# Rearranged use of the PSUM banks by the edge-attribute transposes, the G3 products and the output projection in the graph-attention loop

A Trainium2 kernel in raw Bass, reviewed for correctness before it was run.

## The reference

~~~python
import numpy as np
import jax
import jax.numpy as jnp
def _softmax(x, axis=-1):
    return jax.nn.softmax(x, axis=axis)
def _gelu(x):
    return jax.nn.gelu(x, approximate=True)
def _silu(x):
    return jax.nn.silu(x)
def _sigmoid(x):
    return jax.nn.sigmoid(x)
def _layernorm(x, axis=-1, eps=1e-05):
    m = jnp.mean(x, axis=axis, keepdims=True)
    v = jnp.var(x, axis=axis, keepdims=True)
    return (x - m) / jnp.sqrt(v + eps)
def _scatter_add(tgt, idx, src, axis=0):
    return tgt.at[idx].add(src)
def _segment_sum(src, seg, n):
    return jax.ops.segment_sum(src, seg, n)
kernel_name = 'mk_gnn_ffn_d1_gnn_r8_17f448'
def setup_inputs(seed: int=0):
    np.random.seed(seed)
    _w = jnp.asarray
    def _rec_inputs():
        import jax
        import jax.numpy as jnp
        _gk = jax.random.key(seed)
        x = -0.0003713 + 1 * jax.random.normal(jax.random.fold_in(_gk, 1), (6250, 256), jnp.float32)
        _s = jax.random.randint(jax.random.fold_in(_gk, 2), (100000,), 0, 6250, jnp.int32)
        _d = jax.random.randint(jax.random.fold_in(_gk, 3), (100000,), 0, 6250, jnp.int32)
        _loop = jnp.arange(6250, dtype=jnp.int32)
        src = jnp.concatenate([_s, _d, _loop])
        dst = jnp.concatenate([_d, _s, _loop])
        _o = jnp.argsort(dst, stable=True)
        src = src[_o]
        dst = dst[_o]
        edge_attr_64 = 0.000189758 + 1.00013 * jax.random.normal(jax.random.fold_in(_gk, 11), (206250, 64), jnp.float32)
        return (x, src, dst, edge_attr_64)
    x, src, dst, edge_attr_64 = _rec_inputs()
    def _L0_gnn_setup():
        import jax, jax.numpy as jnp
        import numpy as np
        N, E, HID, HEADS, EDIM = (6250, 100000, 256, 8, 64)
        C = HID // HEADS
        def _layernorm(x, g, b, eps=1e-05):
            mu = jnp.mean(x, axis=-1, keepdims=True)
            var = jnp.var(x, axis=-1, keepdims=True)
            return (x - mu) * jax.lax.rsqrt(var + eps) * g + b
        def _transformer_conv(x, edge_index, edge_attr, Wq, bq, Wk, bk, Wv, bv, We, Wskip, bskip, Wbeta):
            n = x.shape[0]
            src, dst = (edge_index[0], edge_index[1])
            q = (x @ Wq.T + bq).reshape(n, HEADS, C)
            k = (x @ Wk.T + bk).reshape(n, HEADS, C)
            v = (x @ Wv.T + bv).reshape(n, HEADS, C)
            e = (edge_attr @ We.T).reshape(-1, HEADS, C)
            k_e = k[src] + e
            v_e = v[src] + e
            alpha = jnp.sum(q[dst] * k_e, axis=-1) / np.sqrt(C)
            amax = jax.ops.segment_max(alpha, dst, num_segments=n)
            amax = jnp.where(jnp.isfinite(amax), amax, 0.0)
            ex = jnp.exp(alpha - amax[dst])
            denom = jax.ops.segment_sum(ex, dst, num_segments=n)
            alpha = ex / (denom[dst] + 1e-16)
            out = jax.ops.segment_sum(v_e * alpha[..., None], dst, num_segments=n)
            out = out.reshape(n, HEADS * C)
            x_r = x @ Wskip.T + bskip
            beta = jax.nn.sigmoid(jnp.concatenate([out, x_r, out - x_r], axis=-1) @ Wbeta.T)
            return beta * x_r + (1.0 - beta) * out
        key = jax.random.key(seed)
        ks = jax.random.split(key, 20)
        s_in = 1.0 / np.sqrt(HID)
        s_e = 1.0 / np.sqrt(EDIM)
        s_ff = 1.0 / np.sqrt(4 * HID)
        s_b = 1.0 / np.sqrt(3 * HID)
        return {'x': jax.random.normal(ks[0], (N, HID), jnp.float32), 'edge_index': jax.random.randint(ks[1], (2, E), 0, N, jnp.int32), 'edge_attr': jax.random.normal(ks[2], (E, EDIM), jnp.float32), 'Wq': jax.random.uniform(ks[3], (HID, HID), jnp.float32, -s_in, s_in), 'bq': jnp.zeros((HID,), jnp.float32), 'Wk': jax.random.uniform(ks[4], (HID, HID), jnp.float32, -s_in, s_in), 'bk': jnp.zeros((HID,), jnp.float32), 'Wv': jax.random.uniform(ks[5], (HID, HID), jnp.float32, -s_in, s_in), 'bv': jnp.zeros((HID,), jnp.float32), 'We': jax.random.uniform(ks[6], (HID, EDIM), jnp.float32, -s_e, s_e), 'Wskip': jax.random.uniform(ks[7], (HID, HID), jnp.float32, -s_in, s_in), 'bskip': jnp.zeros((HID,), jnp.float32), 'Wbeta': jax.random.uniform(ks[8], (1, 3 * HID), jnp.float32, -s_b, s_b), 'ln1_g': jnp.ones((HID,), jnp.float32), 'ln1_b': jnp.zeros((HID,), jnp.float32), 'ln2_g': jnp.ones((HID,), jnp.float32), 'ln2_b': jnp.zeros((HID,), jnp.float32), 'W1': jax.random.uniform(ks[9], (4 * HID, HID), jnp.float32, -s_in, s_in), 'b1': jnp.zeros((4 * HID,), jnp.float32), 'W2': jax.random.uniform(ks[10], (HID, 4 * HID), jnp.float32, -s_ff, s_ff), 'b2': jnp.zeros((HID,), jnp.float32)}
    _L0_gnn_all = _L0_gnn_setup()
    _L0_gnn_in = {k: v for k, v in _L0_gnn_all.items() if k in ('Wq', 'bq', 'Wk', 'bk', 'Wv', 'bv', 'We', 'Wskip', 'bskip', 'Wbeta', 'ln1_g', 'ln1_b', 'ln2_g', 'ln2_b', 'W1', 'b1', 'W2', 'b2')}
    del _L0_gnn_all
    def _L0_ffn_setup():
        import jax, jax.numpy as jnp
        import numpy as np
        B, A = (512, 8)
        IN, OUT = (256, 256)
        SH1, SH2 = (256, 128)
        EH1, EH2 = (128, 64)
        E, TOPK = (4, 2)
        def _shared_mlp(x, W1, b1, W2, b2, W3, b3):
            h = jax.nn.relu(x @ W1 + b1)
            h = jax.nn.relu(h @ W2 + b2)
            return h @ W3 + b3
        def _experts_mlp(x, eW1, eb1, eW2, eb2, eW3, eb3):
            h = jax.nn.relu(jnp.einsum('baf,efh->ebah', x, eW1) + eb1[:, None, None, :])
            h = jax.nn.relu(jnp.einsum('ebah,ehg->ebag', h, eW2) + eb2[:, None, None, :])
            o = jnp.einsum('ebag,ego->ebao', h, eW3) + eb3[:, None, None, :]
            return jnp.moveaxis(o, 0, -1)
        key = jax.random.key(seed)
        ks = jax.random.split(key, 16)
        s = 0.05
        return {'x': jax.random.normal(ks[0], (B, A, IN), jnp.float32), 'sW1': jax.random.normal(ks[1], (IN, SH1), jnp.float32) * s, 'sb1': jnp.zeros((SH1,), jnp.float32), 'sW2': jax.random.normal(ks[2], (SH1, SH2), jnp.float32) * s, 'sb2': jnp.zeros((SH2,), jnp.float32), 'sW3': jax.random.normal(ks[3], (SH2, OUT), jnp.float32) * s, 'sb3': jnp.zeros((OUT,), jnp.float32), 'eW1': jax.random.normal(ks[4], (E, IN, EH1), jnp.float32) * s, 'eb1': jnp.zeros((E, EH1), jnp.float32), 'eW2': jax.random.normal(ks[5], (E, EH1, EH2), jnp.float32) * s, 'eb2': jnp.zeros((E, EH2), jnp.float32), 'eW3': jax.random.normal(ks[6], (E, EH2, OUT), jnp.float32) * s, 'eb3': jnp.zeros((E, OUT), jnp.float32), 'gW': jax.random.normal(ks[7], (IN, E), jnp.float32) * s, 'gb': jnp.zeros((E,), jnp.float32)}
    _L0_ffn_all = _L0_ffn_setup()
    _L0_ffn_in = {k: v for k, v in _L0_ffn_all.items() if k in ('sW1', 'sb1', 'sW2', 'sb2', 'sW3', 'sb3', 'eW1', 'eb1', 'eW2', 'eb2', 'eW3', 'eb3', 'gW', 'gb')}
    del _L0_ffn_all
    return {'x': x, 'src': src, 'dst': dst, 'edge_attr_64': edge_attr_64, 'L0_gnn_Wq': _L0_gnn_in['Wq'], 'L0_gnn_bq': _L0_gnn_in['bq'], 'L0_gnn_Wk': _L0_gnn_in['Wk'], 'L0_gnn_bk': _L0_gnn_in['bk'], 'L0_gnn_Wv': _L0_gnn_in['Wv'], 'L0_gnn_bv': _L0_gnn_in['bv'], 'L0_gnn_We': _L0_gnn_in['We'], 'L0_gnn_Wskip': _L0_gnn_in['Wskip'], 'L0_gnn_bskip': _L0_gnn_in['bskip'], 'L0_gnn_Wbeta': _L0_gnn_in['Wbeta'], 'L0_gnn_ln1_g': _L0_gnn_in['ln1_g'], 'L0_gnn_ln1_b': _L0_gnn_in['ln1_b'], 'L0_gnn_ln2_g': _L0_gnn_in['ln2_g'], 'L0_gnn_ln2_b': _L0_gnn_in['ln2_b'], 'L0_gnn_W1': _L0_gnn_in['W1'], 'L0_gnn_b1': _L0_gnn_in['b1'], 'L0_gnn_W2': _L0_gnn_in['W2'], 'L0_gnn_b2': _L0_gnn_in['b2'], 'L0_ffn_sW1': _L0_ffn_in['sW1'], 'L0_ffn_sb1': _L0_ffn_in['sb1'], 'L0_ffn_sW2': _L0_ffn_in['sW2'], 'L0_ffn_sb2': _L0_ffn_in['sb2'], 'L0_ffn_sW3': _L0_ffn_in['sW3'], 'L0_ffn_sb3': _L0_ffn_in['sb3'], 'L0_ffn_eW1': _L0_ffn_in['eW1'], 'L0_ffn_eb1': _L0_ffn_in['eb1'], 'L0_ffn_eW2': _L0_ffn_in['eW2'], 'L0_ffn_eb2': _L0_ffn_in['eb2'], 'L0_ffn_eW3': _L0_ffn_in['eW3'], 'L0_ffn_eb3': _L0_ffn_in['eb3'], 'L0_ffn_gW': _L0_ffn_in['gW'], 'L0_ffn_gb': _L0_ffn_in['gb']}
def reference(x, src, dst, edge_attr_64, L0_gnn_Wq, L0_gnn_bq, L0_gnn_Wk, L0_gnn_bk, L0_gnn_Wv, L0_gnn_bv, L0_gnn_We, L0_gnn_Wskip, L0_gnn_bskip, L0_gnn_Wbeta, L0_gnn_ln1_g, L0_gnn_ln1_b, L0_gnn_ln2_g, L0_gnn_ln2_b, L0_gnn_W1, L0_gnn_b1, L0_gnn_W2, L0_gnn_b2, L0_ffn_sW1, L0_ffn_sb1, L0_ffn_sW2, L0_ffn_sb2, L0_ffn_sW3, L0_ffn_sb3, L0_ffn_eW1, L0_ffn_eb1, L0_ffn_eW2, L0_ffn_eb2, L0_ffn_eW3, L0_ffn_eb3, L0_ffn_gW, L0_ffn_gb):
    import jax
    import jax.numpy as jnp
    def _L0_gnn_ref(x, edge_index, edge_attr, Wq, bq, Wk, bk, Wv, bv, We, Wskip, bskip, Wbeta, ln1_g, ln1_b, ln2_g, ln2_b, W1, b1, W2, b2):
        import jax, jax.numpy as jnp
        import numpy as np
        N, E, HID, HEADS, EDIM = (6250, 100000, 256, 8, 64)
        C = HID // HEADS
        def _layernorm(x, g, b, eps=1e-05):
            mu = jnp.mean(x, axis=-1, keepdims=True)
            var = jnp.var(x, axis=-1, keepdims=True)
            return (x - mu) * jax.lax.rsqrt(var + eps) * g + b
        def _transformer_conv(x, edge_index, edge_attr, Wq, bq, Wk, bk, Wv, bv, We, Wskip, bskip, Wbeta):
            n = x.shape[0]
            src, dst = (edge_index[0], edge_index[1])
            q = (x @ Wq.T + bq).reshape(n, HEADS, C)
            k = (x @ Wk.T + bk).reshape(n, HEADS, C)
            v = (x @ Wv.T + bv).reshape(n, HEADS, C)
            e = (edge_attr @ We.T).reshape(-1, HEADS, C)
            k_e = k[src] + e
            v_e = v[src] + e
            alpha = jnp.sum(q[dst] * k_e, axis=-1) / np.sqrt(C)
            amax = jax.ops.segment_max(alpha, dst, num_segments=n)
            amax = jnp.where(jnp.isfinite(amax), amax, 0.0)
            ex = jnp.exp(alpha - amax[dst])
            denom = jax.ops.segment_sum(ex, dst, num_segments=n)
            alpha = ex / (denom[dst] + 1e-16)
            out = jax.ops.segment_sum(v_e * alpha[..., None], dst, num_segments=n)
            out = out.reshape(n, HEADS * C)
            x_r = x @ Wskip.T + bskip
            beta = jax.nn.sigmoid(jnp.concatenate([out, x_r, out - x_r], axis=-1) @ Wbeta.T)
            return beta * x_r + (1.0 - beta) * out
        h = _transformer_conv(x, edge_index, edge_attr, Wq, bq, Wk, bk, Wv, bv, We, Wskip, bskip, Wbeta)
        x = _layernorm(x + h, ln1_g, ln1_b)
        h = jax.nn.gelu(x @ W1.T + b1, approximate=False) @ W2.T + b2
        return _layernorm(x + h, ln2_g, ln2_b)
    def _L0_ffn_ref(x, sW1, sb1, sW2, sb2, sW3, sb3, eW1, eb1, eW2, eb2, eW3, eb3, gW, gb):
        import jax, jax.numpy as jnp
        import numpy as np
        B, A = (512, 8)
        IN, OUT = (256, 256)
        SH1, SH2 = (256, 128)
        EH1, EH2 = (128, 64)
        E, TOPK = (4, 2)
        def _shared_mlp(x, W1, b1, W2, b2, W3, b3):
            h = jax.nn.relu(x @ W1 + b1)
            h = jax.nn.relu(h @ W2 + b2)
            return h @ W3 + b3
        def _experts_mlp(x, eW1, eb1, eW2, eb2, eW3, eb3):
            h = jax.nn.relu(jnp.einsum('baf,efh->ebah', x, eW1) + eb1[:, None, None, :])
            h = jax.nn.relu(jnp.einsum('ebah,ehg->ebag', h, eW2) + eb2[:, None, None, :])
            o = jnp.einsum('ebag,ego->ebao', h, eW3) + eb3[:, None, None, :]
            return jnp.moveaxis(o, 0, -1)
        all_out = _experts_mlp(x, eW1, eb1, eW2, eb2, eW3, eb3)
        shared = _shared_mlp(x, sW1, sb1, sW2, sb2, sW3, sb3)
        gates = jax.nn.softmax(x @ gW + gb, axis=-1)
        topv, topi = jax.lax.top_k(gates, TOPK)
        topw = jax.nn.softmax(topv, axis=-1)
        sel = jnp.take_along_axis(all_out, topi[:, :, None, :], axis=-1)
        gated = jnp.sum(sel * topw[:, :, None, :], axis=-1)
        return shared + gated
    edge_index = jnp.stack([src, dst])
    x = x + _L0_gnn_ref(_layernorm(x, axis=-1), edge_index, edge_attr_64, L0_gnn_Wq, L0_gnn_bq, L0_gnn_Wk, L0_gnn_bk, L0_gnn_Wv, L0_gnn_bv, L0_gnn_We, L0_gnn_Wskip, L0_gnn_bskip, L0_gnn_Wbeta, L0_gnn_ln1_g, L0_gnn_ln1_b, L0_gnn_ln2_g, L0_gnn_ln2_b, L0_gnn_W1, L0_gnn_b1, L0_gnn_W2, L0_gnn_b2)
    x = x + _L0_ffn_ref(_layernorm(x, axis=-1)[None], L0_ffn_sW1, L0_ffn_sb1, L0_ffn_sW2, L0_ffn_sb2, L0_ffn_sW3, L0_ffn_sb3, L0_ffn_eW1, L0_ffn_eb1, L0_ffn_eW2, L0_ffn_eb2, L0_ffn_eW3, L0_ffn_eb3, L0_ffn_gW, L0_ffn_gb)[0]
    return x
_drawn_inputs = setup_inputs
def setup_inputs(seed=0):
    import zlib
    import numpy as np
    out = dict(_drawn_inputs(seed))
    spreads = {'L0_gnn_bq': (0.0, 0.8),
     'L0_gnn_bk': (0.0, 2.0),
     'L0_gnn_bv': (0.0, 0.276),
     'L0_gnn_bskip': (0.0, 0.317),
     'L0_gnn_ln1_g': (1.0, 0.2),
     'L0_gnn_ln1_b': (0.0, 0.1),
     'L0_gnn_ln2_g': (1.0, 0.2),
     'L0_gnn_ln2_b': (0.0, 0.1),
     'L0_gnn_b1': (0.0, 0.463),
     'L0_gnn_b2': (0.0, 0.1),
     'L0_ffn_sb1': (0.0, 0.772),
     'L0_ffn_sb2': (0.0, 0.373),
     'L0_ffn_sb3': (0.0, 0.1),
     'L0_ffn_eb1': (0.0, 2.0),
     'L0_ffn_eb2': (0.0, 0.8),
     'L0_ffn_eb3': (0.0, 0.1),
     'L0_ffn_gb': (0.0, 0.687)}
    factors = {'L0_gnn_Wk': 3.831}
    for name, (base, spread) in spreads.items():
        noise = np.random.default_rng([zlib.crc32(name.encode()), seed]).standard_normal(out[name].shape)
        drawn = base * np.exp(spread * noise) if base else spread * noise
        out[name] = jnp.asarray(drawn.astype(out[name].dtype))
    for name, factor in factors.items():
        out[name] = (out[name] * factor).astype(out[name].dtype)
    return out
~~~

## The kernel before

This version failed with a data race:

~~~text
PsumBankConflict: PSUM bank conflict (core 0): Activation READ(pZ) and the earlier PE WRITE(pZ) both use PSUM bank 4, partitions 0-31, and nothing orders them: the earlier instruction is PE instruction #329 and engine Activation is only synchronized with PE instructions through #324. Two engines may not access one 2048-byte PSUM bank within the same 32-partition quadrant at the same time, reads included and whether or not their bytes overlap (here partitions 0-127 on PE and 0-127 on Activation): the bank is one single-ported RAM per partition and the hardware does not arbitrate. On trn2 the NEFF runs to completion and NRT reports TRAINIUM_NC_ERROR_TYPE_PSUM_COLLISION (NRT_EXEC_COMPLETED_WITH_ERR, code 1004), a colliding read can return corrupted data and a colliding Activation or DVE write is mostly dropped; measured for every pairing of a PE write, an Activation read or write and a DVE read or write in one block, clean across quadrants and across banks. Order the two with a semaphore wait, or put them on different banks. (neuron-cc's scheduler fences such pairs, in a pass concourse does not run; Tile serializes the accesses to each PSUM bank.)
Prior Instruction I-2688 :  PE Matmult out=[dt.float32@pZ_set+448:[[512, 128], [1, 64]]] in=[dt.float32@ident_set:[[128, 64], [1, 64]], dt.float32@F31_set+512:[[640, 64], [1, 128]]] start_tensor_calc=True stop_tensor_calc=True is_transpose=True tile_size=(64, 128) tile_position=(0, 0)  update:S[ea_filled]++1
[cut]
~~~

Parts that the change does not touch are left out, as marked.

~~~python
from contextlib import ExitStack
import numpy as np
import concourse.bass as bass
from concourse import mybir
F32 = mybir.dt.float32
I32 = mybir.dt.int32
U32 = mybir.dt.uint32
ALU = mybir.AluOpType
ACT = mybir.ActivationFunctionType
AX = mybir.AxisListType
P = 128
BIG = 1.0e30
FLOOR = 1.0e29
LN_EPS = 1e-5
def mean_and_var(dve, ch, stats, mean, var, n):
    ch.step(dve.tensor_tensor(mean[:, :], stats[:, :, 1], stats[:, :, 4], ALU.subtract))
    ch.step(dve.tensor_tensor(var[:, :], mean[:, :], mean[:, :], ALU.mult))
    ch.step(dve.scalar_tensor_tensor(out=var[:, :], in0=var[:, :], scalar=n / 4.0, in1=stats[:, :, 2], op0=ALU.mult, op1=ALU.add))
    ch.step(dve.tensor_tensor(var[:, :], var[:, :], stats[:, :, 5], ALU.add))
    ch.step(dve.tensor_scalar(var[:, :], var[:, :], 1.0 / n, None, ALU.mult))
    ch.step(dve.tensor_tensor(mean[:, :], stats[:, :, 1], stats[:, :, 4], ALU.add))
    ch.step(dve.tensor_scalar(mean[:, :], mean[:, :], 0.5, None, ALU.mult))
def build(nc, a, out):
    N = out.shape[0]
    D = a["x"].shape[1]
    NP = a["x"].shape[0]
    NB = NP // P
    H = 8
    C = D // H
    DE = a["edge_attr"].shape[1]
    GN = P // H
    GB = P // GN
    NG = NB * GB
    T = a["tiles"]
    CH = T * P
    E = a["edges"]
    NCH = a["dst"].shape[0] // P
    KD = D // P
    CW = C + 1
    SCALE = 1.0 / float(np.sqrt(C))
    SLOTS = 4
    W7 = 7 if NB % 7 == 0 else 1
    N7 = NB // W7
    HID = a["W1T"].shape[1]
    KH = HID // P
    NE = a["gW"].shape[1]
    EH2 = a["eW2"].shape[2]
    ON = GN // 2
    NO = 2 * NG
    OW = CH // 2
    TO = T // 2
    HP = P // 2
    SW = OW + HP
    KB = SW // P
    HR = P // C
    assert T == 5 and KB * P == SW and DE == HP
    KV = 2 * D
    FP = KV + DE
    BLK = DE
    ZW = P + DE
    K3 = DE + GN
    BC = -(-(NO + 1) // P)
    xn_d = nc.dram_tensor("xn_rows", [NP, D], F32, kind="Internal").ap()
    kv_d = nc.dram_tensor("kv_rows", [NP, KV], F32, kind="Internal").ap()
    q_d = nc.dram_tensor("q_cols", [KD, P, NP + P], F32, kind="Internal").ap()
    src_d = nc.dram_tensor("src_front", [HP + a["src"].shape[0]], I32, kind="Internal").ap()
    bk_d = nc.dram_tensor("bk_row", [D], F32, kind="Internal").ap()
    bound_d = nc.dram_tensor("bounds", [BC * P], I32, kind="Internal").ap()
# ... lines 69 to 74 left out
    def sem(name):
        return top.enter_context(nc.semaphore(name))
# ... lines 77 to 83 left out
    with top:
        def sbt(stack, name, shape, dt=F32):
            return stack.enter_context(nc.sbuf_tensor(name, shape, dt))
        def pst(stack, name, shape, dt=F32):
            return stack.enter_context(nc.psum_tensor(name, shape, dt))
        ident = sbt(top, "ident", [P, P])
        U = sbt(top, "U", [P, NB, H * CW])
# ... lines 91 to 94 left out
        with mid:
# ... lines 96 to 102 left out
            with ExitStack() as s1:
# ... lines 104 to 151 left out
                WKT = 2
                with nc.Block() as block:
                    @block.sync
                    def _(sp):
                        sp.dma_start(firsts[:, :], a["dst_first"].partition_broadcast(P)).then_inc(first_landed, 16)
                        for i in range(N7):
                            sp.dma_start(U[:, i * W7:(i + 1) * W7, 0:D], x_d[:, i * W7:(i + 1) * W7, :]).then_inc(x_landed[i], 16)
                        sp.dma_start(bk_d.rearrange("(d o) -> d o", o=1), a["W3"][:, DE:DE + 1]).then_inc(bk_stored, 16)
                        sp.dma_start(Wk[:, :, :], a["Wk"].rearrange("(k p) f -> p k f", p=P)).then_inc(wq_landed, 16)
                        sp.dma_start(WqT[:, :, :], a["WqT"].rearrange("(k p) c -> p k c", p=P)).then_inc(wq_landed, 16)
# ... lines 162 to 205 left out
                    def _(pool):
                        pool.memset(ident[:, :], 0.0).then_inc(consts_ready, 1)
                        pool.iota(rowi[:, :], pattern=[[ON * P, BC]], base=0, channel_multiplier=ON).then_inc(bval_ready, 1)
                        pool.wait_ge(consts_ready, 1)
# ... lines 210 to 320 left out
                    def _(act):
                        ch = Chain(act, "act1")
                        act.wait_ge(wv_landed, 48)
                        for f in range(KD):
                            act.wait_ge(tp_filled, f + 1)
                            act.activation(Wkv[:, f, 0:6 * BLK].rearrange("p (o c) -> p o c", c=3 * BLK)[:, :, 0:P],
                                           tp[f % 2][:, 0:KD * P].rearrange("p (o c) -> p o c", c=P), ACT.Copy).then_inc(tp_emptied, 1)
                        act.wait_ge(stats_done, 1)
                        act.activation(lnv[:, :], var[:, :], ACT.Ln, bias=epsc[:, 0:1]).then_inc(rstd_done, 1)
# ... lines 330 to 332 left out
                        def transposed(i, j):
                            n = WKT + i * W7 + j
                            act.wait_ge(tp_filled, n + 1)
                            act.activation(xT[i % 2][:, :, j * P:(j + 1) * P], tp[n % 2][:, 0:KD * P].rearrange(
                                "p (k n) -> p k n", n=P), ACT.Copy).then_inc(tp_emptied, 1)
                        for j in range(W7):
                            transposed(0, j)
# ... lines 340 to 352 left out
                    def _(pe):
# ... lines 354 to 359 left out
                        def transpose_rows(i, j):
# ... lines 361 to 363 left out
                            for c in range(KD):
                                t = pe.transpose(tp[n % 2][:, c * P:(c + 1) * P], xs[i % 2][:, j, c * P:(c + 1) * P], ident[:, :])
                            t.then_inc(tp_filled, 1)
                        def project_rows(i, j):
# ... lines 368 to 391 left out
            with ExitStack() as s2:
                F = [sbt(s2, f"F{i}", [P, T, FP]) for i in range(SLOTS)]
                F3 = [sbt(s2, f"F3{i}", [P, CH]) for i in range(SLOTS)]
                srci = [sbt(s2, f"srci{i}", [P, 2 * KB], I32) for i in range(GB)]
                FT = [sbt(s2, f"FT{i}", [P, KD, CH]) for i in range(2)]
# ... lines 397 to 399 left out
                PT = sbt(s2, "PT", [P, KB, P])
                Zs = sbt(s2, "Zs", [P, ZW])
                outT = sbt(s2, "outT", [P, KD, 2, HP])
                zeaT = sbt(s2, "zeaT", [P, HR, 2, HP])
# ... lines 404 to 411 left out
                ldiag = sbt(s2, "ldiag", [P, GB, GN])
                We = sbt(s2, "We", [P, KD, DE])
                Utmp = sbt(s2, "Utmp", [P, H, CW])
                ring = [pst(s2, f"ring{i}", [P, 4 * P]) for i in range(2)]
                pS = pst(s2, "pS", [P, 4 * P])
                pPT = pst(s2, "pPT", [P, 4 * P])
                pZ = pst(s2, "pZ", [P, 4 * P])
                pZv = pst(s2, "pZv", [P, 4 * P])
                pZe = pst(s2, "pZe", [P, 4 * P])
                pM = pst(s2, "pM", [P, 4 * P])
                HB = GB // 2
                PAIRS = [(t, min(t + 2, T)) for t in range(0, T, 2)]
                RB = len(PAIRS) * GB
# ... lines 425 to 427 left out
                qb_landed = [sem(f"qb_landed{i}") for i in range(2)]
                qh_ready = [sem(f"qh_ready{i}") for i in range(2)]
                idx_landed = [sem(f"idx_landed{i}") for i in range(GB)]
                f3_landed = [sem(f"f3_landed{i}") for i in range(SLOTS)]
                gathered = [sem(f"gathered{i}") for i in range(SLOTS)]
                IDX, F3N = 32, 64
                slot_free, idx_ready = sem("slot_free"), sem("idx_ready")
                ea_filled, ea_emptied = sem("ea_filled"), sem("ea_emptied")
                load_turns, gather_turns = sem("load_turns"), sem("gather_turns")
                neq_done, pass_ready = sem("neq_done"), sem("pass_ready")
                ring_filled, ring_emptied = sem("ring_filled"), sem("ring_emptied")
                g3_filled, g3_emptied = sem("g3_filled"), sem("g3_emptied")
                s_done, max_done, p_done = sem("s_done"), sem("max_done"), sem("p_done")
                pt_filled, pt_emptied = sem("pt_filled"), sem("pt_emptied")
                z_out, zt_filled, copied = sem("z_out"), sem("zt_filled"), sem("copied")
                dM_done, corr_done, cdiag_done, proj_done, merged = (
                    sem("dM_done"), sem("corr_done"), sem("cdiag_done"), sem("proj_done"), sem("merged"))
                blank = sem("blank")
                def long_loop(eng):
# ... lines 447 to 450 left out
                with nc.Block() as block:
                    @block.sync
                    def _(sp):
                        src_t = src_d[HP:]
                        def load_indices(oa, ob, j):
                            s, done = srci[j % GB], idx_landed[j % GB]
                            sp.dma_start(s[:, 0:KB], src_t[bass.ds(oa, KB * P)].rearrange("(t p) -> p t", p=P)).then_inc(done, 16)
                            sp.dma_start(s[:, KB:2 * KB], src_d[bass.ds(ob, KB * P)].rearrange("(t p) -> p t", p=P)).then_inc(done, 16)
                        def load_edges(oa, ob, j):
                            s = j % SLOTS
                            for o, at in enumerate((oa, ob)):
                                cols = slice(o * OW, (o + 1) * OW)
                                sp.dma_start(F3[s][DE:K3, cols].bitcast(I32), a["dst"][bass.ds(at, OW)].partition_broadcast(GN)
                                             ).then_inc(f3_landed[s], 16)
                                sp.dma_start(F3[s][0:DE, cols], a["edge_attrT"][:, bass.ds(at, OW)]).then_inc(f3_landed[s], 16)
                        def load_q(half, first):
                            sp.dma_start(qb[half][:, :, :], q_v[:, :, bass.ds(first, HP)]).then_inc(qb_landed[half], 16)
                        def starts(first, n):
                            _, at = nc.values_load_multi_w_load_instructions(
                                offs[0:1, bass.ds(first, n)], engines=[mybir.EngineType.SP], min_val=0, max_val=E,
                                skip_runtime_bounds_check_because="clamped to E by the vector engine")
                            return at
# ... lines 473 to 475 left out
                        for i in range(2):
                            load_q(i, i * HP)
                        sp.dma_start(We[:, :, :], a["W3"].rearrange("(k p) f -> p k f", p=P)[:, :, 0:DE]).then_inc(we_landed, 16)
                        for j in range(2):
                            load_edges(at[2 * j], at[2 * j + 1], j)
                        load_indices(at[4], at[5], 2)
                        longest, loop = long_loop(sp)
                        with loop as e0:
# ... lines 484 to 486 left out
                            with sp.Fori(0, NB) as b:
                                it = sp.snap(ps * NB + b)
                                for j in range(GB):
                                    if j % HB == 0:
                                        at = starts(b * (2 * GB) + 2 * (j + 2), 2 * (HB + 1))
                                        sp.wait_ge(qh_ready[j // HB], it * KD + KD)
                                        sp.sem_inc(load_turns, 1)
                                        load_q(j // HB, (b + 1) * P + (j // HB) * HP)
# ... lines 495 to 503 left out
                    def _(pool):
                        def gather(j):
                            s = j % SLOTS
                            for t in range(T):
                                col = t if t < KB else t + 1
                                pool.indirect_dma_start(
                                    out=F[s][:, t, 0:KV], out_offset=None, in_=kv_d,
                                    in_offset=bass.IndirectOffsetOnAxis(ap=srci[j % GB][:, col:col + 1], axis=0),
                                ).then_inc(gathered[s], 16)
                        for j in range(2):
# ... lines 514 to 527 left out
                    def _(dve):
# ... lines 529 to 534 left out
                        dve.memset(pZv[:, :], 0.0).then_inc(blank, 1)
                        dve.memset(pZe[0:DE, :], 0.0).then_inc(blank, 1)
                        dve.memset(outT[:, :, :, :], 0.0).then_inc(blank, 1)
                        dve.memset(zeaT[:, :, :, :], 0.0).then_inc(blank, 1)
                        ch.step(dve.memset(cdiag[:, :, :], 0.0))
                        ch.step(dve.memset(ldiag[:, :, :], 0.0))
                        dve.sem_inc(cdiag_done, 1)
                        ch.step(dve.memset(nM[:, :, :], FLOOR))
                        ch.step(dve.tensor_scalar(offs[:, NO:NO + 2 * GB], offs[:, 0:2 * GB], float(OW), float(E), ALU.add, ALU.min))
# ... lines 544 to 550 left out
                        def neq(j, c, value):
                            dve.wait_ge(f3_landed[j], value)
                            dve.tensor_scalar(F3[j][DE:K3, :], F3[j][DE:K3, :].bitcast(I32), nid[DE:K3, c], None,
                                              ALU.not_equal).then_inc(neq_done, 1)
                        def maximum(j, value):
# ... lines 556 to 561 left out
                        def spread(half, value):
                            dve.wait_ge(qb_landed[half], value)
                            for c in range(KD):
                                dve.tensor_tensor(
                                    qh[half][:, c, :, :].rearrange("p x (h n) -> p x h n", n=ON),
                                    qb[half][:, c, :].rearrange("p (x n) -> p x n", n=ON)[:, :, None, :].to_broadcast([P, HP // ON, HR, ON]),
                                    hmask[:, None, :, None].to_broadcast([P, HP // ON, HR, ON]), ALU.mult).then_inc(qh_ready[half], 1)
                        def halves_out(half, value):
                            dve.wait_ge(zt_filled, value)
# ... lines 571 to 574 left out
                            for c in range(KD):
                                m = dve.tensor_copy(zeaT[c * DE:(c + 1) * DE, :, half, :].rearrange("p h (x n) -> p x h n", n=ON),
                                                    pZe[0:DE, :].rearrange("p (c x h n) -> p c x h n", c=KD, h=HR, n=ON)[:, c, :, :, :])
                            m.then_inc(copied, 1)
                        def merge(block, value):
                            dve.wait_ge(proj_done, value)
                            Ub = U[:, block, :].rearrange("p a (h c) -> p (a h) c", c=CW)
                            ch.step(dve.tensor_tensor(Utmp[:, :, :], Ub,
                                                      pM[:, H * CW:H * CW + H][:, :, None].to_broadcast([P, H, CW]), ALU.mult))
                            ch.step(dve.tensor_tensor(Ub, Utmp[:, :, :],
                                                      pM[:, 0:H * CW].rearrange("p (h c) -> p h c", c=CW), ALU.add))
                            dve.sem_inc(merged, 1)
                        def diagonal(dst, col):
                            return dve.tensor_tensor(dst[:, :, :], col[:, :, None].to_broadcast([P, GB, GN]),
# ... lines 589 to 594 left out
                            neq(j, slice(j, j + 1), F3N)
                        maximum(0, 1)
                        pt_out(1)
                        base = ch.n
                        BATCH = GB + 5
                        longest, loop = long_loop(dve)
                        with loop as e0:
                            ps = e0 // OW
                            pbase = ps * (NB * BATCH + 2)
                            with dve.Fori(0, NB) as b:
                                it = dve.snap(ps * NB + b)
                                nb = dve.snap((b + 1) % NB)
                                pb = dve.snap((b + (NB - 1)) % NB)
                                ch.base, ch.n = dve.snap(pbase + b * BATCH + base), 0
                                for j in range(GB):
                                    if j == 1:
                                        merge(bass.ds(pb, 1), it + 1)
                                    neq((j + 2) % SLOTS, bass.ds(b * GB + (j + 2), 1), it * (2 * F3N) + F3N * ((j + 2) // SLOTS + 1))
                                    if j == GB - 1:
                                        dve.wait_ge(p_done, it * GB + GB)
                                        ch.step(diagonal(ldiag, lsum))
                                        dve.wait_ge(max_done, it * GB + GB)
                                        dve.tensor_sub(dM[:, :], nMn[:, :], nMo[:, :]).then_inc(dM_done, 1)
                                        ch.step(dve.tensor_copy(nM[:, bass.ds(b, 1), :].rearrange("p a g -> p (a g)"), nMn[:, :]))
                                        dve.wait_ge(dM_done, it + 1)
                                        ch.step(dve.tensor_copy(nMo[:, :], nM[:, bass.ds(nb, 1), :].rearrange("p a g -> p (a g)")))
                                    maximum((j + 1) % GB, it * GB + (j + 2))
                                    if j == 0:
                                        halves_out(1, it * GB + 1)
                                    if j == HB:
                                        halves_out(0, it * GB + (HB + 1))
                                    if j % HB == HB - 1:
                                        spread(j // HB, it * 16 + 32)
                                    pt_out(it * GB + (j + 2))
                                    join_indices((j + 3) % GB, it * IDX + IDX * (1 if j + 3 < GB else 2))
                                dve.wait_ge(corr_done, it + 1)
                                diagonal(cdiag, corr).then_inc(cdiag_done, 1)
                                assert ch.n == BATCH, ch.n
                            ch.base, ch.n = pbase + NB * BATCH + base, 0
                            ch.step(dve.tensor_scalar(offs[:, 0:NO], offs[:, 0:NO], float(OW), float(E), ALU.add, ALU.min))
                            ch.step(dve.tensor_scalar(offs[:, NO:NO + 2 * GB], offs[:, 0:2 * GB], float(OW), float(E), ALU.add, ALU.min))
                            dve.sem_inc(pass_ready, 1)
                        it = blocks_done(dve, longest)
                        ch = Chain(dve, "dve2e")
                        halves_out(1, it * GB + 1)
                        merge(slice(NB - 1, NB), it + 1)
                    @block.scalar
                    def _(act):
                        def ft_out(j, q, n, value):
                            t0, t1 = PAIRS[q]
                            w = (t1 - t0) * P
                            act.wait_ge(ring_filled, value)
                            act.activation(FT[j % 2][:, :, t0 * P:t1 * P], ring[n % 2][:, 0:KD * w].rearrange("p (k e) -> p k e", e=w),
                                           ACT.Copy).then_inc(ring_emptied, 1)
                        def weights(j, value):
                            act.wait_ge(max_done, value)
                            act.activation(Pw[:, :], pS[:, 0:SW], ACT.Exp, bias=nMn[:, j:j + 1],
                                           accum_out=lsum[:, j:j + 1]).then_inc(p_done, 1)
                        def ea_out(s, value):
                            act.wait_ge(ea_filled, value)
                            act.activation(F[s][:, :, KV:FP], pZ[:, ZW:ZW + T * DE].rearrange("p (t d) -> p t d", d=DE), ACT.Copy
                                           ).then_inc(ea_emptied, 1)
                        def g3_out(half, value):
                            act.wait_ge(g3_filled, value)
                            act.activation(G3[half][0:DE, :, :, :].rearrange("p c x r -> p (c x r)"), pM[0:DE, :], ACT.Copy
                                           ).then_inc(g3_emptied, 1)
                        act.sem_inc(z_out, 1)
                        g3_out(0, 1)
                        n = 0
                        for j in range(2):
                            for q in range(len(PAIRS)):
                                ft_out(j, q, n, n + 1)
                                n += 1
                        weights(0, 1)
                        ea_out(0, 1)
                        longest, loop = long_loop(act)
                        with loop as e0:
                            ps = e0 // OW
                            with act.Fori(0, NB) as b:
                                it = act.snap(ps * NB + b)
                                rb = act.snap(it * RB + RING0)
                                for j in range(GB):
                                    for q in range(len(PAIRS)):
                                        m = j * len(PAIRS) + q
                                        ft_out(j, q, RING0 + m, rb + (m + 1))
                                        if q == 0:
                                            weights((j + 1) % GB, it * GB + (j + 2))
                                    act.wait_ge(slot_free, it * GB + (SLOTS + j + 1))
                                    act.activation(Zs[:, :], pZ[:, 0:ZW], ACT.Copy).then_inc(z_out, 1)
                                    ea_out((j + 1) % SLOTS, it * GB + (j + 2))
                                    if j == 2:
                                        g3_out(1, it * 2 + 2)
                                    if j == 5:
                                        g3_out(0, it * 2 + 3)
                                    if j == GB - 1:
                                        act.wait_ge(dM_done, it + 1)
                                        act.activation(corr[:, :], dM[:, :], ACT.Exp).then_inc(corr_done, 1)
                    @block.tensor
                    def _(pe):
                        def g3(half):
                            for c in range(KD):
                                m = pe.matmul(pM[0:DE, c * HR * HP:(c + 1) * HR * HP], We[:, c, :],
                                              qh[half][:, c, :, :].rearrange("p x r -> p (x r)"), start=True, stop=True)
                            m.then_inc(g3_filled, 1)
                        def ft(j, q, n):
                            t0, t1 = PAIRS[q]
                            w = (t1 - t0) * P
                            for t in range(t0, t1):
                                for k in range(KD):
                                    m = pe.transpose(ring[n % 2][:, k * w + (t - t0) * P:k * w + (t - t0 + 1) * P],
                                                     F[j][:, t, k * 3 * BLK:k * 3 * BLK + P], ident[:, :])
                            m.then_inc(ring_filled, 1)
                        def scores(j, s):
                            half, g = j // HB, (j % HB) * 2
                            for x in range(2):
                                for c in range(KD):
                                    for o in range(2):
# ... lines 712 to 716 left out
                                        else:
                                            m = pe.matmul(pS[rows, cols], G3[half][0:K3, c, g + o, :],
                                                          F3[s][0:K3, o * OW:(o + 1) * OW], start=False, stop=True)
                            m.then_inc(s_done, 1)
                        def pt():
                            for t in range(KB):
                                m = pe.transpose(pPT[:, t * P:(t + 1) * P], Pw[:, t * P:(t + 1) * P], ident[:, :])
                            m.then_inc(pt_filled, 1)
                        def z_part(s, t):
                            for c in range(KD):
                                for o in range(2):
                                    rows = slice(c * HP + o * C, c * HP + (o + 1) * C)
                                    blocks = F[s][:, o * TO + t, :].rearrange("p (x d) -> p x d", d=BLK)
                                    f = blocks[:, 2:9:3, :] if c == 0 else blocks[:, 6:9, :]
                                    m = pe.matmul(pZ[rows, 0:ZW].rearrange("p (x d) -> p x d", d=BLK), PT[:, t, rows], f,
                                                  start=(t == 0), stop=(t == KB - 1))
                            return m
                        def ea_rows(s):
                            for t in range(T):
                                m = pe.transpose(pZ[:, ZW + t * DE:ZW + (t + 1) * DE], F3[s][0:DE, t * P:(t + 1) * P], ident[0:DE, 0:DE])
                            m.then_inc(ea_filled, 1)
                        def zt(j):
                            g = slice((j % HB) * HP, (j % HB + 1) * HP)
                            pe.transpose(pZv[:, :].rearrange("p (c r) -> p c r", c=KD)[:, :, g], Zs[:, 0:P], ident[:, :])
                            pe.transpose(pZe[0:DE, :].rearrange("p (c r) -> p c r", c=KD)[:, :, g], Zs[:, P:ZW], ident[:, :]).then_inc(zt_filled, 1)
                        def project():
                            byhead = pM[:, 0:H * CW].rearrange("p (h c) -> p h c", c=CW)
                            pairs = pM[:, 0:H * CW].rearrange("p (k h c) -> p k h c", k=KD, c=CW)
                            for c in range(KD):
                                pe.matmul(byhead[:, c * HR:(c + 1) * HR, 0:C], outT[:, c, :, :].rearrange("p a n -> p (a n)"),
                                          ident[:, :].rearrange("p (h c) -> p h c", c=C), start=(c == 0), stop=False)
                            for h in range(HR):
                                pe.matmul(pairs[:, :, h, 0:C], zeaT[:, h, :, :].rearrange("p a n -> p (a n)"), WeP[:, h, :].rearrange("p (k c) -> p k c", k=KD),
                                          start=False, stop=False)
                            pe.matmul(byhead[:, :, C], ldiag[:, :, :].rearrange("p g n -> p (g n)"), selh[:, :], start=False, stop=False)
                            pe.matmul(pM[:, H * CW:H * CW + H], cdiag[:, :, :].rearrange("p g n -> p (g n)"), selh[:, :],
                                      start=False, stop=True).then_inc(proj_done, 1)
                        pe.sem_inc(zt_filled, 1)
                        pe.wait_ge(we_landed, 16)
                        pe.wait_ge(qh_ready[0], KD)
                        g3(0)
                        n = 0
                        for j in range(2):
# ... lines 760 to 766 left out
                        pe.wait_ge(neq_done, 1)
                        pe.wait_ge(g3_emptied, 1)
                        pe.wait_ge(blank, 8)
                        scores(0, 0)
# ... lines 771 to 773 left out
                        longest, loop = long_loop(pe)
                        with loop as e0:
                            ps = e0 // OW
                            with pe.Fori(0, NB) as b:
                                it = pe.snap(ps * NB + b)
                                rb = pe.snap(it * RB + RING0)
                                for j in range(GB):
                                    m = j * len(PAIRS)
                                    s, s2 = j % SLOTS, (j + 2) % SLOTS
                                    if j % HB == HB - 1:
                                        pe.wait_ge(g3_emptied, it * 2 + (2 if j < HB else 3))
                                    pe.wait_ge(ring_emptied, rb + m)
                                    pe.wait_ge(neq_done, it * GB + (j + 2))
                                    pe.wait_ge(p_done, it * GB + (j + 1))
                                    scores((j + 1) % GB, (j + 1) % SLOTS)
                                    pe.wait_ge(pt_emptied, it * GB + (j + 1))
                                    pe.wait_ge(ea_emptied, it * GB + (j + 1))
                                    pe.wait_ge(z_out, it * GB + (j + 1))
                                    for t in range(KB):
                                        z = z_part(s, t)
                                        if t == KB - 1:
                                            z.then_inc(slot_free, 1)
                                        if t == 0:
                                            pe.wait_ge(gathered[s2], it * (16 * T * 2) + 16 * T * ((j + 2) // SLOTS + 1))
                                        pe.wait_ge(ring_emptied, rb + (m + t - 1))
                                        ft(s2, t, RING0 + m + t)
                                    ea_rows((j + 1) % SLOTS)
                                    if j == 2:
                                        pe.wait_ge(merged, it + 1)
                                        pe.wait_ge(qh_ready[1], it * KD + KD)
                                        g3(1)
                                    if j == 5:
                                        pe.wait_ge(g3_emptied, it * 2 + 2)
                                        pe.wait_ge(qh_ready[0], it * KD + 2 * KD)
                                        g3(0)
                                    pe.wait_ge(p_done, it * GB + (j + 2))
                                    pt()
                                    if j % HB == 0:
                                        pe.wait_ge(copied, it * 2 + (1 if j < HB else 2))
                                    pe.wait_ge(z_out, it * GB + (j + 2))
                                    zt(j)
                                    if j == 0:
                                        pe.wait_ge(g3_emptied, it * 2 + 1)
                                        pe.wait_ge(cdiag_done, it + 1)
                                        project()
                        it = blocks_done(pe, longest)
                        pe.wait_ge(copied, it * 2 + 1)
                        pe.wait_ge(g3_emptied, it * 2 + 1)
                        pe.wait_ge(cdiag_done, it + 1)
                        project()
        with ExitStack() as s3:
            W = W7
            xnb = sbt(s3, "xnb", [P, W, D])
            xb = sbt(s3, "xb", [P, W, D])
            ob = sbt(s3, "ob", [P, W, D])
            db = sbt(s3, "db", [P, W, D])
            tb = sbt(s3, "tb", [P, W, D])
            yb = sbt(s3, "yb", [P, W, D])
            accb = sbt(s3, "accb", [P, W, D])
            rT = sbt(s3, "rT", [P, KD, W * P])
            h1 = sbt(s3, "h1", [P, KH, 4 * P])
            sh1 = sbt(s3, "sh1", [P, KD, 4 * P])
            sh2 = sbt(s3, "sh2", [P, 4 * P])
# ... lines 837 to 875 left out
            NATS = 3
# ... lines 877 to 881 left out
            NPT = len(parts)
            assert NPT <= 2
            HIDN = NPT * (KH + KD + 1 + 2 * NE)
            NATN = W * (3 + NE)
# ... lines 886 to 896 left out
            with nc.Block() as block:
                @block.sync
                def _(sp):
# ... lines 900 to 932 left out
                    if N7 > 1:
                        with sp.Fori(1, N7) as i:
                            sp.wait_ge(xn_used, i)
                            sp.dma_start(xnb[:, :, :], xn_v[:, bass.ds(i * W, W), :]).then_inc(xn_landed, 16)
                            sp.wait_ge(x_used, i)
                            sp.dma_start(xb[:, :, :], x_d[:, bass.ds(i * W, W), :]).then_inc(xb_landed, 16)
                @block.gpsimd
                def _(pool):
# ... lines 941 to 945 left out
                    if N7 > 1:
                        with pool.Fori(0, N7 - 1) as i:
                            pool.wait_ge(out_ready, i + 1)
                            pool.sem_inc(store_turns, 1)
                            pool.dma_start(out[bass.ds(i * W * P, W * P), :].rearrange("(j p) d -> p j d", p=P), accb[:, :, :]
                                           ).then_inc(out_stored, 16)
                            pool.wait_ge(out_stored, i * 16 + 16)
# ... lines 953 to 1096 left out
                def _(act):
# ... lines 1098 to 1100 left out
                    with act.Fori(0, N7) as i:
                        hid_i = act.snap(i * HIDN)
                        hn = [0]
                        def transposed(r, p):
                            for j in range(*parts[p]):
                                act.wait_ge(tr_filled, i * (3 * W) + (r * W + j + 1))
                                act.activation(rT[:, :, j * P:(j + 1) * P], tr[j % 2][:, 0:KD * P].rearrange(
                                    "p (k n) -> p k n", n=P), ACT.Copy).then_inc(tr_emptied, 1)
                        def exp_z(p):
                            tt = slice(*parts[p])
# ... lines 1111 to 1244 left out
def kernel(**inputs):
# ... lines 1246 to 1248 left out
    N, D = g["x"].shape
    E, DE = g["edge_attr_64"].shape
    NP = -(-N // P) * P
    tiles = -(-int(E * 16 * 1.1) // (N * P))
    CH = tiles * P
    EP = -(-(E + CH) // P) * P
# ... lines 1255 to 1282 left out
    for name, v in arrays.items():
        maps[f"in_{name}"] = np.ascontiguousarray(v)
        aps[name] = nc.dram_tensor(f"in_{name}", v.shape, mybir.dt.from_np(v.dtype), kind="ExternalInput").ap()
    aps["tiles"], aps["edges"] = tiles, E
    out = nc.dram_tensor("out_dram", (N, D), F32, kind="ExternalOutput").ap()
# ... lines 1288 to 1292 left out
~~~

## The change

The edge-attribute transposes leave the bank that holds the weighted sums and move to `pM`, which already serves `g3` and `project`. Each trip then uses `pM` in turns: an optional `project` or `g3` early in the trip, its evacuation during the weighted-sum matmuls, then `ea_rows` and its evacuation. `project` moves from the end of trip 0 to trip 1, `merge` follows `maximum`, and `g3_out` runs first in its trip, so that each evacuation overlaps other PE work.

~~~diff
--- before.py
+++ after.py
@@ -606,10 +606,8 @@
                                 nb = dve.snap((b + 1) % NB)
                                 pb = dve.snap((b + (NB - 1)) % NB)
                                 ch.base, ch.n = dve.snap(pbase + b * BATCH + base), 0
                                 for j in range(GB):
-                                    if j == 1:
-                                        merge(bass.ds(pb, 1), it + 1)
                                     neq((j + 2) % SLOTS, bass.ds(b * GB + (j + 2), 1), it * (2 * F3N) + F3N * ((j + 2) // SLOTS + 1))
                                     if j == GB - 1:
                                         dve.wait_ge(p_done, it * GB + GB)
                                         ch.step(diagonal(ldiag, lsum))
@@ -618,8 +616,10 @@
                                         ch.step(dve.tensor_copy(nM[:, bass.ds(b, 1), :].rearrange("p a g -> p (a g)"), nMn[:, :]))
                                         dve.wait_ge(dM_done, it + 1)
                                         ch.step(dve.tensor_copy(nMo[:, :], nM[:, bass.ds(nb, 1), :].rearrange("p a g -> p (a g)")))
                                     maximum((j + 1) % GB, it * GB + (j + 2))
+                                    if j == 1:
+                                        merge(bass.ds(pb, 1), it + 1)
                                     if j == 0:
                                         halves_out(1, it * GB + 1)
                                     if j == HB:
                                         halves_out(0, it * GB + (HB + 1))
@@ -651,9 +651,9 @@
                             act.activation(Pw[:, :], pS[:, 0:SW], ACT.Exp, bias=nMn[:, j:j + 1],
                                            accum_out=lsum[:, j:j + 1]).then_inc(p_done, 1)
                         def ea_out(s, value):
                             act.wait_ge(ea_filled, value)
-                            act.activation(F[s][:, :, KV:FP], pZ[:, ZW:ZW + T * DE].rearrange("p (t d) -> p t d", d=DE), ACT.Copy
+                            act.activation(F[s][:, :, KV:FP], pM[:, 0:T * DE].rearrange("p (t d) -> p t d", d=DE), ACT.Copy
                                            ).then_inc(ea_emptied, 1)
                         def g3_out(half, value):
                             act.wait_ge(g3_filled, value)
                             act.activation(G3[half][0:DE, :, :, :].rearrange("p c x r -> p (c x r)"), pM[0:DE, :], ACT.Copy
@@ -673,20 +673,20 @@
                             with act.Fori(0, NB) as b:
                                 it = act.snap(ps * NB + b)
                                 rb = act.snap(it * RB + RING0)
                                 for j in range(GB):
+                                    if j == 2:
+                                        g3_out(1, it * 2 + 2)
+                                    if j == 5:
+                                        g3_out(0, it * 2 + 3)
                                     for q in range(len(PAIRS)):
                                         m = j * len(PAIRS) + q
                                         ft_out(j, q, RING0 + m, rb + (m + 1))
                                         if q == 0:
                                             weights((j + 1) % GB, it * GB + (j + 2))
                                     act.wait_ge(slot_free, it * GB + (SLOTS + j + 1))
                                     act.activation(Zs[:, :], pZ[:, 0:ZW], ACT.Copy).then_inc(z_out, 1)
                                     ea_out((j + 1) % SLOTS, it * GB + (j + 2))
-                                    if j == 2:
-                                        g3_out(1, it * 2 + 2)
-                                    if j == 5:
-                                        g3_out(0, it * 2 + 3)
                                     if j == GB - 1:
                                         act.wait_ge(dM_done, it + 1)
                                         act.activation(corr[:, :], dM[:, :], ACT.Exp).then_inc(corr_done, 1)
                     @block.tensor
@@ -732,9 +732,9 @@
                                                   start=(t == 0), stop=(t == KB - 1))
                             return m
                         def ea_rows(s):
                             for t in range(T):
-                                m = pe.transpose(pZ[:, ZW + t * DE:ZW + (t + 1) * DE], F3[s][0:DE, t * P:(t + 1) * P], ident[0:DE, 0:DE])
+                                m = pe.transpose(pM[:, t * DE:(t + 1) * DE], F3[s][0:DE, t * P:(t + 1) * P], ident[0:DE, 0:DE])
                             m.then_inc(ea_filled, 1)
                         def zt(j):
                             g = slice((j % HB) * HP, (j % HB + 1) * HP)
                             pe.transpose(pZv[:, :].rearrange("p (c r) -> p c r", c=KD)[:, :, g], Zs[:, 0:P], ident[:, :])
@@ -785,10 +785,19 @@
                                     pe.wait_ge(ring_emptied, rb + m)
                                     pe.wait_ge(neq_done, it * GB + (j + 2))
                                     pe.wait_ge(p_done, it * GB + (j + 1))
                                     scores((j + 1) % GB, (j + 1) % SLOTS)
+                                    pe.wait_ge(ea_emptied, it * GB + (j + 1))
+                                    if j == 1:
+                                        pe.wait_ge(cdiag_done, it + 1)
+                                        project()
+                                    if j == 2:
+                                        pe.wait_ge(qh_ready[1], it * KD + KD)
+                                        g3(1)
+                                    if j == 5:
+                                        pe.wait_ge(qh_ready[0], it * KD + 2 * KD)
+                                        g3(0)
                                     pe.wait_ge(pt_emptied, it * GB + (j + 1))
-                                    pe.wait_ge(ea_emptied, it * GB + (j + 1))
                                     pe.wait_ge(z_out, it * GB + (j + 1))
                                     for t in range(KB):
                                         z = z_part(s, t)
                                         if t == KB - 1:
@@ -796,30 +805,24 @@
                                         if t == 0:
                                             pe.wait_ge(gathered[s2], it * (16 * T * 2) + 16 * T * ((j + 2) // SLOTS + 1))
                                         pe.wait_ge(ring_emptied, rb + (m + t - 1))
                                         ft(s2, t, RING0 + m + t)
+                                    if j == 1:
+                                        pe.wait_ge(merged, it + 1)
+                                    if j == 2:
+                                        pe.wait_ge(g3_emptied, it * 2 + 2)
+                                    if j == 5:
+                                        pe.wait_ge(g3_emptied, it * 2 + 3)
                                     ea_rows((j + 1) % SLOTS)
-                                    if j == 2:
-                                        pe.wait_ge(merged, it + 1)
-                                        pe.wait_ge(qh_ready[1], it * KD + KD)
-                                        g3(1)
-                                    if j == 5:
-                                        pe.wait_ge(g3_emptied, it * 2 + 2)
-                                        pe.wait_ge(qh_ready[0], it * KD + 2 * KD)
-                                        g3(0)
                                     pe.wait_ge(p_done, it * GB + (j + 2))
                                     pt()
                                     if j % HB == 0:
                                         pe.wait_ge(copied, it * 2 + (1 if j < HB else 2))
                                     pe.wait_ge(z_out, it * GB + (j + 2))
                                     zt(j)
-                                    if j == 0:
-                                        pe.wait_ge(g3_emptied, it * 2 + 1)
-                                        pe.wait_ge(cdiag_done, it + 1)
-                                        project()
                         it = blocks_done(pe, longest)
                         pe.wait_ge(copied, it * 2 + 1)
-                        pe.wait_ge(g3_emptied, it * 2 + 1)
+                        pe.wait_ge(ea_emptied, it * GB + 1)
                         pe.wait_ge(cdiag_done, it + 1)
                         project()
         with ExitStack() as s3:
             W = W7
~~~

## The check

The check is the build for the chip, then a run in the instruction-level simulator with its race detector on. The run must end, and the outputs must be finite and agree with the reference within bounds. The ways it can end:

A. it passes
B. a data race: two accesses to the same memory (SBUF, PSUM or DRAM) that nothing orders, a PSUM bank conflict among them
C. a semaphore race: a wait that different increments can meet, or an increment or clear that is not ordered with a wait and can change what the wait sees
D. deadlock or hang: instructions wait on each other for ever, whether the build finds the cycle, the simulator stops, or the run times out
E. NaN or inf turns up in an output or on the way
F. wrong values: finite, but they differ from the reference by more than the check allows
G. a read of memory that was never written or still holds another tile's data, or an access out of bounds
H. the build refuses the kernel: no space, an operand or instruction that the hardware rules do not allow, or a check of the builder such as low-precision accumulation
I. the chip stops the program with an error

## The review, before the run

Sizes: NB=49, GB=8, HB=4, SLOTS=4, T=5, KB=3, DE=64, ZW=192, KD=2, three PAIRS, RB=24. Eight 2 KiB PSUM tensors fill the eight banks. By the Trainium skill's page "PSUM — Partial Sum Buffer", two engines on one bank and quadrant collide even when both only read, so every handover of a bank needs an ordering.

**pZ (the old failure).** Only `z_part` writes it now. ACT reads it after `slot_free`, which the last `z_part` matmul raises. The next `z_part` waits `z_out >= it*8+j+1`, counting the initial `sem_inc`. Closed.

**pM, the place that deserves the least trust.** PE writes it in three ways; ACT and DVE both read it.
- Every trip: `pe.wait_ge(ea_emptied, it * GB + (j + 1))` now precedes any pM write. The prologue supplies 1 and each trip adds 1, so it covers the previous trip's `ea_out`.
- j=1: `project`, then `proj_done`, then DVE `merge` with two chained reads, then `merged`. PE waits `merged >= it+1` before `ea_rows`. ACT's previous read reaches DVE through `ea_emptied` and `proj_done`. Its next read follows `merged` and `ea_filled`.
- j=2: `g3(1)`, `g3_out(1, it*2+2)`, then PE waits `g3_emptied >= it*2+2` before `ea_rows`.
- j=5: the same with `it*2+3`. The count is 1 from the prologue plus two per block.
- Epilogue: `ea_emptied >= it*8+1` covers the last `ea_out`; the last `g3_out` was already awaited at j=5.
- Prologue: `g3_emptied >= 1` precedes `scores(0, 0)`. The first `ea_rows` is in omitted lines. It needs the landed F3 data that `neq_done` proves, so it should lie in the three lines after `scores(0, 0)`.

**Deadlock.**
- j=1: DVE runs `maximum(2, it*8+3)` before `merge`. PE issues `scores(2)` before `project`, so `s_done` arrives. ACT's `weights(2)` gets `max_done` before DVE blocks. `project` needs `ea_emptied` from ACT trip 0 and `cdiag_done` from the previous block.
- j=2: ACT blocks first on `g3_filled`. Before `g3(1)`, PE needs only `ring_emptied` rb+6, `p_done` it*8+3 and `ea_emptied` it*8+3, all raised by ACT in trip 1. It also needs `neq_done` it*8+4 from DVE trip 1, and `qh_ready[1]` from the previous block's j=7 or the prologue.
- j=5: the same with rb+15, it*8+6 and it*8+6. `qh_ready[0]` reaches it*2+4 at DVE j=3, which needs nothing from PE trip 5.

No cycle found.

**Data of the moved project.** PE's `copied >= it*2+1` at j=0 shows that both halves of `outT` and `zeaT` are in place. The next overwrite is `halves_out(0)` at j=4, after `merge` has waited `proj_done`. `ldiag` is rewritten at j=7 and `cdiag` after j=7. `merge` still updates block `pb`.

**DVE chain.** `merge` changes place but keeps two steps, so `BATCH = GB + 5` and the assert are unaffected.

**G3.** `G3[1]` is refilled at j=2 and first read by `scores(4)` at j=3. `G3[0]` is refilled at j=5, after `scores(3)` at j=2, and read at j=7. Both reads have waits.

**Edge rows.** Five 64-column transposes fill `pM[:, 0:320]`, inside one bank. `ea_out` writes `F[s][:, :, KV:FP]`, disjoint from the gathers' `0:KV`. `z_part` of that slot follows the `ea_emptied` wait. F3 column 256 starts the tile that holds both halves, as the index columns 0, 1, 2, 4, 5 do.

**Accumulation bits.** `project` starts with `start=(c == 0)`, which clears the bits of the whole bank on all quadrants. Leftover transpose or `g3` data is therefore overwritten, not added to. No accumulation group is open in pM when `ea_rows` or `g3` starts one.

**Other banks.** `pS` is held by `p_done`, `pPT` by `pt_emptied`, the rings by `ring_emptied`, and `pZv`/`pZe` by `copied`. None loses a wait.

**Numerics.** The arithmetic is the same. The remaining risk is code that the earlier run never reached, and the omitted lines.

A 0.79, B 0.07, C 0.02, D 0.04, E 0.01, F 0.04, G 0.01, H 0.01, I 0.01
Forecast: A

## The result

The version passed the check.

## Why

The failing run names the hazard. The printed prior instruction is the transpose at `pZ_set+448` that raises `ea_filled`. Since `ZW + t * DE` is 448 for t=4, it is the last transpose of one `ea_rows` call. In the old loop `ea_rows` followed the last `z_part` without waiting for `z_out`, while ACT could still be copying `pZ[:, 0:ZW]` to `Zs`. The columns differ but the bank is the same.

**`pZ` now.** Only `z_part` writes it. ACT reads it after `slot_free`, and the next `z_part` waits on `pe.wait_ge(z_out, it * GB + (j + 1))`. The initial `act.sem_inc(z_out, 1)` makes that count exact.

**`pM` now.** It is handed round in each trip.
- `pe.wait_ge(ea_emptied, it * GB + (j + 1))` stands before `project` and `g3`. The prologue's `ea_out(0, 1)` gives 1 and each trip adds 1. Left at its old place after them, it would let PE write `pM` while ACT was still reading the edge rows.
- In trip 1 DVE reads `pM` in `merge`, and PE waits `merged >= it + 1` before `ea_rows`. Without that wait the transposes could overwrite columns 0 to 319 while DVE reads columns 0 to 271.
- In trips 2 and 5 PE waits `g3_emptied` at `it * 2 + 2` and `it * 2 + 3`. One prologue increment and two per block meet these exactly.
- After the loop, `pe.wait_ge(ea_emptied, it * GB + 1)` covers the last `ea_out`. The old `g3_emptied` wait does not reach that far. The `cdiag_done` wait that follows does so indirectly, by way of `corr_done`, which ACT raises after that `ea_out` in its program order, so here the new wait is direct but not the only ordering.

**Order on ACT.** `g3_out` had to move ahead of `ea_out`; the change puts it at the head of its trip. Suppose it had stayed behind `ea_out`. In trip 2, ACT would stand at `ea_out`, waiting for `ea_filled`, with `g3_out` still to come. PE would stand before `ea_rows`, waiting for `g3_emptied`, with the transposes that raise `ea_filled` still to come. Neither could move. With `g3_out` first, ACT waits only for `g3(1)`. PE reaches that through waits met by trip 1 or earlier work.

**Moved `project`.** By trip 1 of block `it`, PE has already passed `copied >= it * 2 + 1` in trip 0, so both halves of `outT` and `zeaT` are complete. Their next overwrite is `halves_out(0, ...)` at j=4, after `merge` has waited for `proj_done`. `ldiag` and `cdiag` change only from j=7 on.

**Leftover data.** Edge rows stay in `pM` columns that `project` then uses. Its first matmul has `start=(c == 0)`. The Trainium skill's PSUM page says such a matmul clears the written-bits of the whole bank over the quadrants it writes, so later `start=False` matmuls overwrite stale columns once and then accumulate. With `start=False` throughout, the sums could have included edge attributes.

**Moved `merge`.** By the counts, the old place would also have been ordered, because `project` in trip 1 needs nothing from DVE trip 1. The new place lets `maximum` release ACT's `weights` before DVE waits for `proj_done`.

What is not settled: the slips above are reasoned and not run. The first `ea_rows` and the body of `Chain` are left out, so their part rests on the pass. Nothing shows whether the new order is faster. The earlier run stopped at its conflict and tells nothing of later trips.

## On a chip

The simulator pass leaves timing and chip-side numerics open; no chip run is shown. The Trainium skill's PSUM page says an increment on a sequencer instruction is not a completion signal, so `dve.sem_inc(merged, 1)` protects `pM` only if `ch.step`, whose lines are left out, waits for the `merge` reads to finish. The detector's pass supports that ordering.

## The review in hindsight

The forecast was right. The deciding step was the ledger for `pM`: the printed handovers were paired with waits, with prologue increments counted in, and then the waits were walked for cycles in trips 1, 2 and 5. The point about `start=(c == 0)` closed one route to wrong values.

Two places were thinner than they looked. The review called `merge` "two chained reads" and went on to `merged`, without saying that this increment is a separate `sem_inc` and so leans on `Chain`. It also checked that the new `g3_out` position works but did not say that the old one would have locked ACT and PE against each other. That is the strongest reason the move belongs to the change.

For the first `ea_rows` the review reasoned from F3 data and marked the lines as omitted, which was fair.

## What to carry to other kernels

When a buffer moves to a PSUM bank that already has other users, list every writer and reader of that bank over all the trips of a block, with prologue and epilogue, and name a wait for each handover. Disjoint columns do not help, as the failing run shows. Then walk each engine's program order again: a new wait on one engine can require moving the matching evacuation earlier on another. Check too that the next accumulation in the bank begins with a start flag on a matmul that covers the quadrants the group writes, since it inherits whatever the new user left there, and that no other group in those quadrants is still open, since the flag clears its written-bits as well.
